# A change to a kernel

A Trainium2 kernel in raw Bass. Each change is traced through the code before it is run; then its result is given, and at the end why.

## The inputs

From the reference program:

~~~python
kernel_name = 'mk_seq_postln_d1_jaxref_r8_9f6494'
_drawn_inputs = setup_inputs
def setup_inputs(seed: int=0):
    np.random.seed(seed)
    _w = jnp.asarray
    def _L0_attn_setup():
        import jax, jax.numpy as jnp
        import numpy as np
        import math
        DIM = 128
        NUM_HEADS = 16
        HEAD_DIM = DIM // NUM_HEADS
        BATCH = 4
        SEQ = 512
        def _feature_map(x, R):
            x = x / math.sqrt(HEAD_DIM)
            proj = jnp.einsum('bhnd,dm->bhnm', x, R)
            sq_norm = jnp.sum(x * x, axis=-1, keepdims=True)
            return jnp.exp(proj - 0.5 * sq_norm)
        key = jax.random.key(seed)
        ks = jax.random.split(key, 10)
        s = 1.0 / math.sqrt(DIM)
        return {'x': jax.random.normal(ks[0], (BATCH, SEQ, DIM), dtype=jnp.float32), 'Wq': jax.random.normal(ks[1], (DIM, DIM), dtype=jnp.float32) * s, 'bq': jax.random.normal(ks[2], (DIM,), dtype=jnp.float32) * 0.01, 'Wk': jax.random.normal(ks[3], (DIM, DIM), dtype=jnp.float32) * s, 'bk': jax.random.normal(ks[4], (DIM,), dtype=jnp.float32) * 0.01, 'Wv': jax.random.normal(ks[5], (DIM, DIM), dtype=jnp.float32) * s, 'bv': jax.random.normal(ks[6], (DIM,), dtype=jnp.float32) * 0.01, 'Wo': jax.random.normal(ks[7], (DIM, DIM), dtype=jnp.float32) * s, 'bo': jax.random.normal(ks[8], (DIM,), dtype=jnp.float32) * 0.01, 'R': jax.random.normal(ks[9], (HEAD_DIM, HEAD_DIM), dtype=jnp.float32) * 0.4}
    _L0_attn_in = _L0_attn_setup()
    def _L0_ffn_setup():
        import jax, jax.numpy as jnp
        import numpy as np
        E, H, I, K = (8, 128, 256, 2)
        B, S = (4, 256)
        key = jax.random.key(seed)
        k1, k2, k3, k4 = jax.random.split(key, 4)
        x = jax.random.normal(k1, (B, S, H), dtype=jnp.float32)
        router_w = jax.random.uniform(k2, (E, H), dtype=jnp.float32, minval=-1.0, maxval=1.0) / np.sqrt(H).astype(np.float32)
        w13 = jax.random.normal(k3, (E, H, 2 * I), dtype=jnp.float32) * 0.02
        w2 = jax.random.normal(k4, (E, I, H), dtype=jnp.float32) * 0.02
        return {'x': x, 'router_w': router_w, 'w13': w13, 'w2': w2}
    _L0_ffn_in = _L0_ffn_setup()
    _d = {'L0_attn_x': _L0_attn_in['x'], 'L0_attn_Wq': _L0_attn_in['Wq'], 'L0_attn_bq': _L0_attn_in['bq'], 'L0_attn_Wk': _L0_attn_in['Wk'], 'L0_attn_bk': _L0_attn_in['bk'], 'L0_attn_Wv': _L0_attn_in['Wv'], 'L0_attn_bv': _L0_attn_in['bv'], 'L0_attn_Wo': _L0_attn_in['Wo'], 'L0_attn_bo': _L0_attn_in['bo'], 'L0_attn_R': _L0_attn_in['R'], 'L0_ffn_router_w': _L0_ffn_in['router_w'], 'L0_ffn_w13': _L0_ffn_in['w13'], 'L0_ffn_w2': _L0_ffn_in['w2']}
    _x0 = _d['L0_attn_x']
    _d['L0_attn_x'] = jax.random.normal(jax.random.fold_in(jax.random.key(seed), 1), (32, 256, 128), dtype=_x0.dtype)
    del _x0
    return _d
def setup_inputs(seed=0):
    import zlib
    import numpy as np
    out = dict(_drawn_inputs(seed))
    spreads = {}
    factors = {'L0_attn_bq': 8.0,
     'L0_attn_bk': 8.0,
     'L0_attn_bo': 8.0,
     'L0_ffn_router_w': 8.0,
     'L0_ffn_w13': 8.0,
     'L0_ffn_w2': 8.0}
    for name, (base, spread) in spreads.items():
        noise = np.random.default_rng([zlib.crc32(name.encode()), seed]).standard_normal(out[name].shape)
        drawn = base * np.exp(spread * noise) if base else spread * noise
        out[name] = jnp.asarray(drawn.astype(out[name].dtype))
    for name, factor in factors.items():
        out[name] = (out[name] * factor).astype(out[name].dtype)
    return out
~~~

## The kernel

This version passes the check below. Parts that the changes do not touch are left out, as marked.

~~~python
from contextlib import ExitStack
import numpy as np
import concourse.bass as bass
from concourse import mybir
ALU = mybir.AluOpType
ACT = mybir.ActivationFunctionType
F32 = mybir.dt.float32
F32R = mybir.dt.float32r
BF16 = mybir.dt.bfloat16
U32 = mybir.dt.uint32
I32 = mybir.dt.int32
AX_X = mybir.AxisListType.X
P = 128
DIM = 128
HEADS = 16
HEAD_DIM = DIM // HEADS
BATCHES, SEQ = 32, 256
TOKENS = BATCHES * SEQ
EXPERTS = 8
INNER = 256
TOP_K = 2
LN_EPS = 1e-5
GT = 4
GROUPS = TOKENS // (GT * P)
TILES = TOKENS // P
HALVES = 2
HALF_GROUPS = GROUPS // HALVES
CONSTANTS = 10
PAYLOAD = 4
ROW = DIM + PAYLOAD
CHOICES = TOP_K * TOKENS
HALF_CHOICES = CHOICES // HALVES
UNROLL = 12
BLOCKS = -(-(HALF_CHOICES // P + EXPERTS - 1) // UNROLL) * UNROLL
REGION = TOKENS // HALVES + P
HALF_ROWS = EXPERTS * REGION + UNROLL * P
FILLS = HALVES * (EXPERTS + UNROLL)
TURNS = HALVES * BLOCKS // UNROLL
LEAD = 4
HALF_PAIRS = HALF_GROUPS // 2
FIRST_PAIRS = TURNS // 2 + 1
def moe_kernel(nc, x, weights_fold, weights_rest, w13, w2, out):
    with ExitStack() as ctx:
        def sb(name, shape, dt=F32):
            return ctx.enter_context(nc.sbuf_tensor(name, shape, dt))
        def bank(name, shape, dt=F32):
            return ctx.enter_context(nc.psum_tensor(name, shape, dt))
        def sem(name):
            return ctx.enter_context(nc.semaphore(name))
        sorted_rows = nc.dram_tensor("sorted_rows", [HALVES * HALF_ROWS, ROW], F32, kind="Internal").ap()
        expert_out = nc.dram_tensor("expert_out", [CHOICES + FILLS * P, DIM], F32, kind="Internal").ap()
# ... lines 52 to 68 left out
        before = sb("before", [P, P], BF16)
# ... lines 70 to 74 left out
        minus_half = sb("minus_half", [P, GT])
# ... lines 76 to 85 left out
        x_all = sb("x_all", [P, TILES, DIM])
# ... lines 87 to 139 left out
        w_diff = sb("w_diff", [P, UNROLL])
        blk_w = sb("blk_w", [P, UNROLL])
        blk_dst = sb("blk_dst", [P, UNROLL], U32)
        pair_in = sb("pair_in", [P, 2, 2, TOP_K, 2 * DIM])
        total = sb("total", [P, 2, GT, DIM])
        stats2 = sb("stats2", [P, 2, GT, 6])
        meanvar2 = sb("meanvar2", [P, 2, GT, 2])
        var_eps2 = sb("var_eps2", [P, 2, GT])
        rstd2 = sb("rstd2", [P, 2, GT])
        shift2 = sb("shift2", [P, 2, GT])
        fin = sb("fin", [P, 2, GT, DIM])
        B = [bank(f"bank{n}", [P, 512]) for n in range(8)]
        fold_in, rest_in, xg_in = sem("fold_in"), sem("rest_in"), sem("xg_in")
        w13_in, w2_in, w13_h, w13_l = sem("w13_in"), sem("w2_in"), sem("w13_h"), sem("w13_l")
# ... lines 154 to 156 left out
        filled = [sem(f"filled{h}") for h in range(HALVES)]
        blk_loaded = [sem(f"blk_loaded{u}") for u in range(UNROLL)]
        blk_stored = [sem(f"blk_stored{u}") for u in range(UNROLL)]
        pair_loaded = [sem("pair_loaded0"), sem("pair_loaded1")]
        fin_stored = [sem("fin_stored0"), sem("fin_stored1")]
        c_pool, c_dve, c_pe, c_act = sem("c_pool"), sem("c_dve"), sem("c_pe"), sem("c_act")
        pe_xT, pe_q, pe_k, pe_v, pe_fq, pe_fk = (sem(n) for n in ("pe_xT", "pe_q", "pe_k", "pe_v", "pe_fq", "pe_fk"))
        pe_kT, pe_kv, pe_att, pe_attT, pe_wo = (sem(n) for n in ("pe_kT", "pe_kv", "pe_att", "pe_attT", "pe_wo"))
# ... lines 165 to 175 left out
        f_add, f_stat, f_mv, f_eps, f_rstd, f_shift, f_fin = (sem(n) for n in ("f_add", "f_stat", "f_mv", "f_eps", "f_rstd", "f_shift", "f_fin"))
        x_tok = x.rearrange("(n h) (p t) d -> n p h t d", n=GROUPS, h=2, t=2)
        def x_group(n):
            return x_all[:, n * GT:(n + 1) * GT, :].rearrange("p (h t) d -> p h t d", h=2)
        def live(g):
            return not isinstance(g, int) or 0 <= g < GROUPS
        def first(g):
            return isinstance(g, int) and g == 0
        def bc(ap, axis, shape):
            return ap.unsqueeze(axis).to_broadcast(shape)
        def constants_stand(eng):
            eng.wait_ge(c_dve, CONSTANTS)
        def known(eng, value):
            return value if isinstance(value, int) else eng.compute_val(value)
# ... lines 190 to 204 left out
        def _(sp):
# ... lines 206 to 225 left out
            def fill(h):
                sp.wait_ge(fill_ready, h + 1)
                for s in scattered:
                    sp.wait_ge(s, (h + 1) * (16 * HALF_CHOICES // P // 2))
                starts = nc.values_load_multi_w_load_instructions(
                    fill_at[0:1, h, :], (mybir.EngineType.SP,), min_val=0, max_val=HALVES * HALF_ROWS - P,
                    skip_runtime_bounds_check_because="a region has a block's rows to spare")[1]
                for e in range(EXPERTS):
                    sp.dma_start(sorted_rows[bass.ds(starts[e], P), :], fill_rows[:, h * EXPERTS + e, :]
                                 ).then_inc(filled[h], 16)
# ... lines 236 to 244 left out
            load_groups(HALF_GROUPS + 5, GROUPS)
            def load_turn(i):
                rows = nc.values_load_multi_w_load_instructions(
                    blk_row[0:1, bass.ds(i * UNROLL, UNROLL)], (mybir.EngineType.SP,),
                    min_val=0, max_val=HALVES * HALF_ROWS - P,
                    skip_runtime_bounds_check_because="a block lies in its expert's region or among the stand-ins")[1]
                for u in range(UNROLL):
                    if not (isinstance(i, int) and i == 0):
                        weighted = known(sp, (i - 1) * UNROLL + u + 1)
                        constants_stand(sp)
                        sp.wait_ge(d_yw, weighted)
                    sp.dma_start(blk_in[:, u, :], sorted_rows[bass.ds(rows[u], P), :]).then_inc(blk_loaded[u], 16)
            sp.wait_ge(dummy_out, 16 * HALVES)
            sp.wait_ge(table_ready, 1)
            sp.wait_ge(filled[0], 16 * EXPERTS)
            load_turn(0)
            fill(1)
            with sp.Fori(1, TURNS // 2) as i:
                load_turn(i)
            sp.wait_ge(table_ready, 2)
            sp.wait_ge(filled[1], 16 * EXPERTS)
            load_turn(TURNS // 2)
            pair = expert_out[0:CHOICES, :].rearrange("(n h p t) d -> n p h (t d)", n=GROUPS, h=2, p=P)
            def load_pairs(m):
                for j in range(2):
                    if not (isinstance(m, int) and m == 0):
                        read = known(sp, 2 * m + j - 1)
                        constants_stand(sp)
                        sp.wait_ge(f_add, read)
                    src = pair[2 * m + j] if isinstance(m, int) else \
                        pair[bass.ds(2 * m + j, 1)].rearrange("n p h e -> (n p) h e")
                    sp.dma_start(pair_in[:, j, :, :, :].rearrange("p h a b -> p h (a b)"), src
                                 ).then_inc(pair_loaded[j], 16)
            load_turn(FIRST_PAIRS)
            for u in range(UNROLL):
                sp.wait_ge(blk_stored[u], 16 * (TURNS // 2))
            load_pairs(0)
            with sp.Fori(1, HALF_PAIRS) as m:
                load_turn(FIRST_PAIRS + m)
                load_pairs(m)
            load_turn(TURNS - 1)
            for u in range(UNROLL):
                sp.wait_ge(blk_stored[u], 16 * TURNS)
            with sp.Fori(HALF_PAIRS, 2 * HALF_PAIRS) as m:
                load_pairs(m)
            for j in range(2):
                sp.wait_ge(fin_stored[j], 16 * (GROUPS // 2))
        @block.gpsimd
        def _(pool):
            nc.gpsimd.memset(ident[:, :], 0.0).then_inc(c_pool, 1)
            nc.gpsimd.memset(before[:, :], 1.0).then_inc(c_pool, 1)
            nc.gpsimd.memset(head_mask[:, :, :], 1.0).then_inc(c_pool, 1)
            nc.gpsimd.memset(ones_b[:, :], 1.0)
            nc.gpsimd.memset(minus_half[:, :], -0.5)
            nc.gpsimd.memset(ones8[:, :], 1.0)
            nc.gpsimd.memset(bo_split[:, :, :], 0.0)
            pool.wait_ge(c_pool, 3)
            nc.gpsimd.affine_select(out=ident[:, :], in_=ident[:, :], compare_op=ALU.not_equal, fill=1.0,
                                    base=0, pattern=[[-1, P]], channel_multiplier=1).then_inc(c_pool, 1)
# ... lines 304 to 322 left out
            def turn(i, h, par):
                c, d = i - 2, i - 3
                def scatter(t, k):
                    pool.indirect_dma_start(
                        out=sorted_rows[:, :],
                        out_offset=bass.IndirectOffsetOnAxis(
                            ap=slots[:, 1 - par, t, k:k + 1], axis=0),
                        in_=rows_now[:, 1 - par, t, :],
                        in_offset=None).then_inc(scattered[1 - par], 16)
                if live(c):
                    pool.wait_ge(dv_eps, c + 1)
                    nc.gpsimd.tensor_tensor(rstd[:, :], var_eps[:, :], minus_half[:, :], ALU.pow).then_inc(pl_rstd, 1)
                if live(d):
                    ready = known(pool, d + 1)
                    constants_stand(pool)
                    pool.wait_ge(dv_slot, ready)
                    pool.wait_ge(dv_pay, ready)
                    for t in range(GT):
                        scatter(t, 0)
                        scatter(t, 1)
            pool.wait_ge(c_dve, CONSTANTS)
            stage_a_turns(pool, turn)
            def inverse_std(j, m):
                pool.wait_ge(f_eps, 2 * m + j + 1)
                nc.gpsimd.tensor_tensor(rstd2[:, j, :], var_eps2[:, j, :], minus_half[:, :],
                                        ALU.pow).then_inc(f_rstd, 1)
            def store_turn(i, m=None):
                for u in range(UNROLL):
                    if m is not None and u in (4, 8):
                        inverse_std(u // 4 - 1, m)
                    read = known(pool, i * 2 + (1 if u < UNROLL // 2 else 2))
                    weighted = known(pool, i * UNROLL + u + 1)
                    constants_stand(pool)
                    pool.wait_ge(d_pay, read)
                    pool.wait_ge(d_yw, weighted)
                    pool.indirect_dma_start(
                        out=expert_out[:, :],
                        out_offset=bass.IndirectOffsetOnAxis(ap=blk_dst[:, u:u + 1], axis=0),
                        in_=blk_out[:, u, :], in_offset=None).then_inc(blk_stored[u], 16)
            with pool.Fori(0, FIRST_PAIRS) as i:
                store_turn(i)
            with pool.Fori(0, HALF_PAIRS) as m:
                store_turn(m + FIRST_PAIRS, m)
            store_turn(TURNS - 1)
            with pool.Fori(HALF_PAIRS, 2 * HALF_PAIRS) as m:
                inverse_std(0, m)
                inverse_std(1, m)
        @block.scalar
        def _(act):
            act.wait_ge(c_pe, 2)
            nc.scalar.activation(wqrT[:, :], B[0][:, 0:P], ACT.Copy).then_inc(c_act, 1)
            nc.scalar.activation(wkrT[:, :], B[1][:, 0:P], ACT.Copy).then_inc(c_act, 1)
            nc.scalar.activation(bqr[:, :], B[0][:, P:P + 1], ACT.Copy).then_inc(c_act, 1)
            nc.scalar.activation(bkr[:, :], B[1][:, P:P + 1], ACT.Copy).then_inc(c_act, 1)
            act.wait_ge(rest_in, 16)
            nc.scalar.activation(router_s[:, :], router_in, ACT.Copy, scale=2.0).then_inc(c_act, 1)
            act.wait_ge(c_act, 5)
            def round_weights(experts):
                for e in experts:
                    nc.scalar.activation(w13_hi[:, e, :], w13_s[:, e, :], ACT.Copy, scale=2.0).then_inc(w13_h, 1)
            def turn(i, h, par):
                n, a, b, c = i + 1, i, i - 1, i - 2
# ... lines 385 to 424 left out
                if isinstance(i, int) and 0 <= i < 4:
                    act.wait_ge(w13_in, 16)
                    round_weights(range(i * EXPERTS // 4, (i + 1) * EXPERTS // 4))
            stage_a_turns(act, turn)
            def silu(j, u):
                act.wait_ge(d_h, j + 1)
                nc.scalar.activation(silu_g[:, u % 2, :], B[u % 2][:, 0:INNER], ACT.Silu).then_inc(d_silu, 1)
            def hidden_out(j, u):
                act.wait_ge(d_hT, j + 1)
                nc.scalar.activation(hiddenT[:, u % 2, :], B[2 + u % 2][:, 0:INNER], ACT.Copy).then_inc(d_hTc, 1)
            def round_x(j, u):
                act.wait_ge(d_xT, j + 1)
                nc.scalar.activation(blk_xT_hi[:, u % 2, :], B[4 + u % 2][:, 0:P], ACT.Copy).then_inc(d_xTh, 1)
            out_v = out.rearrange("(n h) (p t) d -> n p h t d", n=GROUPS, h=2, t=2)
            def finish(j, m):
                g = 2 * m + j
                act.wait_ge(f_shift, g + 1)
                if not (isinstance(m, int) and m == 0):
                    act.wait_ge(fin_stored[j], 16 * m)
                for t in range(GT):
                    st = nc.scalar.activation(fin[:, j, t, :], total[:, j, t, :], ACT.Identity,
                                              bias=shift2[:, j, t:t + 1], scale=rstd2[:, j, t:t + 1])
                st.then_inc(f_fin, 1)
                act.wait_ge(f_fin, g + 1)
                dst = out_v[g] if isinstance(g, int) else out_v[bass.ds(g, 1)].rearrange("n p h t d -> (n p) h t d")
                act.dma_start(dst, fin[:, j, :, :].rearrange("p (h t) d -> p h t d", h=2)).then_inc(fin_stored[j], 16)
            def expert_turn(i, start, end, m=None):
                if start:
                    round_x(0, 0)
                    round_x(1, 1)
                for u in range(UNROLL):
                    j = i * UNROLL + u
                    silu(j, u)
                    if not (end and u >= UNROLL - 2):
                        round_x(j + 2, u)
                    if not (start and u == 0):
                        hidden_out(j - 1, (u - 1) % 2)
                    if m is not None and u in (UNROLL - 3, UNROLL - 1):
                        finish((u - UNROLL + 3) // 2, m)
            expert_turn(0, True, False)
            with act.Fori(1, FIRST_PAIRS) as i:
                expert_turn(i, False, False)
            expert_turn(FIRST_PAIRS, False, False, 0)
            with act.Fori(1, HALF_PAIRS) as m:
                expert_turn(m + FIRST_PAIRS, False, False, m)
            expert_turn(TURNS - 1, False, True)
            hidden_out(TURNS * UNROLL - 1, 1)
            with act.Fori(HALF_PAIRS, 2 * HALF_PAIRS) as m:
                finish(0, m)
                finish(1, m)
        @block.vector
        def _(dve):
            dve.wait_ge(c_pool, 8)
            hm = head_mask[:, :, :].rearrange("p h d -> p (h d)")
            nc.vector.tensor_scalar(neg_half_sum[:, :], hm, -0.5 / HEAD_DIM, None, ALU.mult).then_inc(c_dve, 1)
            nc.vector.tensor_copy(iota_e[:, :], iota_ei[:, :]).then_inc(c_dve, 1)
            nc.vector.tensor_copy(tok2_f[:, :], tok2_i[:, :]).then_inc(c_dve, 1)
# ... lines 482 to 484 left out
            nc.vector.tensor_copy(place[:, 0, GT, :], region_i[:, 0, :]).then_inc(c_dve, 1)
            nc.vector.tensor_copy(place[:, HALF_GROUPS + 1, GT, :], region_i[:, 1, :]).then_inc(c_dve, 1)
            nc.vector.tensor_copy(kv_den[:, 0, DIM:DIM + HEADS], head_mask[:, :, 0]).then_inc(c_dve, 1)
            nc.vector.tensor_copy(kv_den[:, 1, DIM:DIM + HEADS], head_mask[:, :, 0]).then_inc(c_dve, 1)
# ... lines 489 to 506 left out
            def turn(i, h, par):
# ... lines 508 to 574 left out
                if live(c):
# ... lines 576 to 594 left out
                    nc.vector.tensor_tensor(either[:, :, :], chosen[:, 0, :, :], chosen[:, 1, :, :],
                                            ALU.add).then_inc(dv_both, 1)
                    dve.wait_ge(ac_exp8, c + 1)
                    nc.vector.tensor_reduce(sum8[:, :], exp8[:, :, :], AX_X, ALU.add).then_inc(dv_sum, 1)
                    dve.wait_ge(dv_sum, c + 1)
                    nc.vector.tensor_scalar(wden[:, :], sum8[:, :], 1e-6, 1.0, ALU.mult, ALU.add).then_inc(dv_wd, 1)
                    dve.wait_ge(dv_wd, c + 1)
                    nc.vector.tensor_tensor(wden2[:, :], wden[:, :], exp8[:, :, 1], ALU.add).then_inc(dv_wd2, 1)
                    pay = rows_now[:, par, :, :]
                    nc.vector.tensor_copy(pay[:, :, DIM:DIM + 1], tok2_f[:, bass.ds(c * GT, GT)].unsqueeze(2))
# ... lines 605 to 607 left out
                    dve.wait_ge(dv_w1, c + 1)
                    nc.vector.scalar_tensor_tensor(pay[:, :, DIM + 3:DIM + 4], exp8[:, :, 1:2], -1.0,
                                                   pay[:, :, DIM + 2:DIM + 3], ALU.add, ALU.mult).then_inc(dv_pay, 1)
                if isinstance(d, int) and d > 0 and d % HALF_GROUPS == HALF_GROUPS - 1:
                    table(h)
                if isinstance(i, int) and 0 <= i < 4:
                    for e in range(i * EXPERTS // 4, (i + 1) * EXPERTS // 4):
                        dve.wait_ge(w13_h, e + 1)
                        nc.vector.scalar_tensor_tensor(w13_lo[:, e, :], w13_s[:, e, :], 2.0,
                                                       w13_hi[:, e, :].bitcast(F32),
                                                       ALU.mult, ALU.subtract).then_inc(w13_l, 1)
            def table(h):
                n = 9 * h
                ends = place[:, (h + 1) * (HALF_GROUPS + 1) - 1, GT, :]
                nc.vector.tensor_copy(fill_at[:, h, :], ends).then_inc(fill_ready, 1)
                nc.vector.tensor_tensor(count_f[:, :], ends, region_f[:, h, :], ALU.subtract).then_inc(tb, 1)
                dve.wait_ge(tb, n + 1)
                nc.vector.tensor_scalar(count_i[:, :], count_f[:, :], float(P - 1), None, ALU.add).then_inc(tb, 1)
                dve.wait_ge(tb, n + 2)
                nc.vector.tensor_scalar(nblk_i[:, :], count_i[:, :], P.bit_length() - 1, None,
                                        ALU.arith_shift_right).then_inc(tb, 1)
                dve.wait_ge(tb, n + 3)
                nc.vector.tensor_copy(nblk_f[:, :], nblk_i[:, :]).then_inc(tb, 1)
                dve.wait_ge(tb, n + 4)
                nc.vector.tensor_tensor_scan(end_f[:, :], ones8[:, :], nblk_f[:, :], 0.0,
                                             ALU.mult, ALU.add).then_inc(tb, 1)
                nc.vector.tensor_scalar(skip_f[:, :], nblk_f[:, :], -float(P), float(REGION),
                                        ALU.mult, ALU.add).then_inc(tb, 1)
                dve.wait_ge(tb, n + 6)
                shape = [P, BLOCKS, EXPERTS]
                nc.vector.tensor_tensor(past[:, :, :], bc(end_f[:, :], 1, shape), bc(blk_f[:, :], 2, shape),
                                        ALU.is_le).then_inc(tb, 1)
                dve.wait_ge(tb, n + 7)
                nc.vector.tensor_tensor(past_skip[:, :, :], past[:, :, :], bc(skip_f[:, :], 1, shape),
                                        ALU.mult).then_inc(tb, 1)
                mine = slice(h * BLOCKS, (h + 1) * BLOCKS)
                nc.vector.tensor_reduce(blk_expert[:, mine], past[:, :, :], AX_X, ALU.add)
                dve.wait_ge(tb, n + 8)
                nc.vector.tensor_reduce(blk_skip[:, :], past_skip[:, :, :], AX_X, ALU.add).then_inc(tb, 1)
                dve.wait_ge(tb, n + 9)
                nc.vector.tensor_scalar(blk_expert_i[:, LEAD + h * BLOCKS:LEAD + (h + 1) * BLOCKS], blk_expert[:, mine], float(EXPERTS - 1), None, ALU.min)
                nc.vector.tensor_tensor(blk_row[:, mine], blk_skip[:, :], blk_row_f[:, h, :],
                                        ALU.add).then_inc(table_ready, 1)
            stage_a_turns(dve, turn)
            def xT_copy(j, u):
                dve.wait_ge(d_xTh, j + 1)
                nc.vector.tensor_tensor(blk_xT_lo[:, u % 2, :], B[4 + u % 2][:, 0:P],
                                        blk_xT_hi[:, u % 2, :].bitcast(F32), ALU.subtract).then_inc(d_xTc, 1)
            def gate_up(j, u):
                dve.wait_ge(d_silu, j + 1)
                nc.vector.tensor_tensor(hidden[:, u % 2, :], silu_g[:, u % 2, :], B[u % 2][:, INNER:2 * INNER],
                                        ALU.mult).then_inc(d_mul, 1)
            def weigh(j, u, again):
                dve.wait_ge(d_y, j + 1)
                if again is not None:
                    dve.wait_ge(blk_stored[u], again)
                nc.vector.scalar_tensor_tensor(blk_out[:, u, :], B[6 + u % 2][:, 0:DIM], blk_w[:, u:u + 1],
                                               blk_in[:, u, 0:DIM], ALU.mult, ALU.add).then_inc(d_yw, 1)
            def payload(i, part, start):
                s = slice(part * UNROLL // 2, (part + 1) * UNROLL // 2)
                for u in range(s.start, s.stop):
                    dve.wait_ge(blk_loaded[u], 16 * (i + 1))
                    if not start:
                        dve.wait_ge(blk_stored[u], 16 * i)
                nc.vector.tensor_tensor(is_second[:, s], blk_in[:, s, DIM + 1],
                                        blk_expert[:, bass.ds(i * UNROLL + s.start, UNROLL // 2)],
                                        ALU.is_equal).then_inc(d_chain, 1)
                dve.wait_ge(d_chain, (i * 2 + part) * 2 + 1)
                nc.vector.tensor_tensor(w_diff[:, s], is_second[:, s], blk_in[:, s, DIM + 3],
                                        ALU.mult).then_inc(d_chain, 1)
                nc.vector.tensor_tensor(blk_dst[:, s], is_second[:, s], blk_in[:, s, DIM], ALU.add)
                dve.wait_ge(d_chain, (i * 2 + part) * 2 + 2)
                nc.vector.tensor_tensor(blk_w[:, s], w_diff[:, s], blk_in[:, s, DIM + 2],
                                        ALU.add).then_inc(d_pay, 1)
            def pair_sum(j, m):
                g = 2 * m + j
                dve.wait_ge(pair_loaded[j], 16 * (m + 1))
                if not (isinstance(m, int) and m == 0):
                    dve.wait_ge(f_fin, g - 1)
                pr = pair_in[:, j, :, :, :].rearrange("p h t (k d) -> p (h t) k d", k=TOP_K)
                nc.vector.tensor_tensor(total[:, j, :, :], pr[:, :, 0, :], pr[:, :, 1, :], ALU.add).then_inc(f_add, 1)
            def pair_stats(j, m):
                dve.wait_ge(f_add, 2 * m + j + 1)
                for t in range(GT):
                    st = nc.vector.bn_stats(stats2[:, j, t, :], total[:, j, t, :])
                st.then_inc(f_stat, 1)
            def pair_var(j, m):
                g = 2 * m + j
                constants_stand(dve)
                dve.wait_ge(f_stat, g + 1)
                for t in range(GT):
                    st = nc.vector.bn_aggr(meanvar2[:, j, t, :], stats2[:, j, t, :])
                st.then_inc(f_mv, 1)
                dve.wait_ge(f_mv, g + 1)
                nc.vector.tensor_scalar(var_eps2[:, j, :], meanvar2[:, j, :, 1], LN_EPS, None,
                                        ALU.add).then_inc(f_eps, 1)
            def pair_shift(j, m):
                dve.wait_ge(f_rstd, 2 * m + j + 1)
                nc.vector.scalar_tensor_tensor(shift2[:, j, :], meanvar2[:, j, :, 0], -1.0, rstd2[:, j, :],
                                               ALU.mult, ALU.mult).then_inc(f_shift, 1)
            steps_of_turn = {1: (pair_sum, 0), 2: (pair_stats, 0), 3: (pair_var, 0), 4: (pair_sum, 1),
                             5: (pair_stats, 1), 6: (pair_var, 1), 8: (pair_shift, 0), 10: (pair_shift, 1)}
            def expert_turn(i, start, end, m=None):
                if start:
                    xT_copy(0, 0)
                    xT_copy(1, 1)
                for u in range(UNROLL):
                    j = i * UNROLL + u
                    if not (start and u < 2):
                        su = (u - 2) % UNROLL
                        again = None if (start or (u < 2 and isinstance(i, int) and i == 1)) else \
                            (16 * i if u >= 2 else 16 * (i - 1))
                        if su == 0:
                            dve.wait_ge(d_pay, 2 * i + 1)
                        elif su == UNROLL // 2:
                            dve.wait_ge(d_pay, 2 * i + 2)
                        weigh(j - 2, su, again)
                    gate_up(j, u)
                    if not (end and u >= UNROLL - 2):
                        xT_copy(j + 2, u)
                    if u == 1:
                        payload(i, 0, start)
                    if u == 1 + UNROLL // 2:
                        payload(i, 1, start)
                    if m is not None and u in steps_of_turn:
                        step, which = steps_of_turn[u]
                        step(which, m)
            expert_turn(0, True, False)
            expert_turn(1, False, False)
            with dve.Fori(2, FIRST_PAIRS) as i:
# ... lines 738 to 741 left out
            expert_turn(TURNS - 1, False, True)
            weigh(TURNS * UNROLL - 2, UNROLL - 2, 16 * (TURNS - 1))
            weigh(TURNS * UNROLL - 1, UNROLL - 1, 16 * (TURNS - 1))
            def pair_turn(m, start):
                pair_sum(0, m)
                pair_stats(0, m)
                if not start:
                    pair_shift(1, m - 1)
                pair_var(0, m)
                pair_sum(1, m)
                pair_stats(1, m)
                pair_shift(0, m)
                pair_var(1, m)
            pair_turn(HALF_PAIRS, True)
            with dve.Fori(HALF_PAIRS + 1, 2 * HALF_PAIRS) as m:
                pair_turn(m, False)
            pair_shift(1, 2 * HALF_PAIRS - 1)
        @block.tensor
        def _(pe):
            pe.wait_ge(c_dve, 11)
            nc.tensor.matmul(B[0][:, 0:P], wq_s[:, :], blk_r[:, :], start=True, stop=True)
            nc.tensor.matmul(B[0][:, P:P + 1], blk_r[:, :], bq_s[:, :], start=True, stop=True).then_inc(c_pe, 1)
            nc.tensor.matmul(B[1][:, 0:P], wk_s[:, :], blk_r[:, :], start=True, stop=True)
            nc.tensor.matmul(B[1][:, P:P + 1], blk_r[:, :], bk_s[:, :], start=True, stop=True).then_inc(c_pe, 1)
            pe.wait_ge(c_act, 5)
            pe.wait_ge(c_dve, 17)
# ... lines 768 to 863 left out
            def experts_of(lo, count):
                return nc.values_load_multi_w_load_instructions(
                    blk_expert_i[0:1, bass.ds(lo + LEAD, count)], (mybir.EngineType.PE,),
                    min_val=0, max_val=EXPERTS - 1,
                    skip_runtime_bounds_check_because="the table holds a count of experts, at most the last")[1]
            def xT_blk(i, u, start):
                j = i * UNROLL + u
                pe.wait_ge(blk_loaded[u], 16 * (i + 1))
                if not start:
                    pe.wait_ge(d_xTc, j - 1)
                nc.tensor.transpose(B[4 + u % 2][:, 0:P], blk_in[:, u, 0:DIM], ident[:, :]).then_inc(d_xT, 1)
# ... lines 875 to 884 left out
            def hidT(j, u, start):
                pe.wait_ge(d_mul, j + 1)
                if not start:
                    pe.wait_ge(d_hTc, j - 1)
                for c in range(2):
                    mm = nc.tensor.transpose(B[2 + u % 2][:, c * P:(c + 1) * P], hidden[:, u % 2, c * P:(c + 1) * P],
                                             ident[:, :])
                mm.then_inc(d_hT, 1)
            def down(j, u, e, start):
                pe.wait_ge(d_hTc, j + 1)
                if not start:
                    pe.wait_ge(d_yw, j - 1)
                for c in range(2):
                    mm = nc.tensor.matmul(B[6 + u % 2][:, 0:DIM], hiddenT[:, u % 2, c * P:(c + 1) * P],
                                          w2_s[:, bass.ds(e, 1), c, :].rearrange("p a d -> p (a d)"),
                                          start=(c == 0), stop=(c == 1))
                mm.then_inc(d_y, 1)
            def expert_turn(i, start, end):
                if start:
                    es = dict(zip(range(UNROLL), experts_of(0, UNROLL)))
                    xT_blk(0, 0, True)
                    xT_blk(0, 1, True)
                else:
                    es = dict(zip(range(-LEAD, UNROLL), experts_of(i * UNROLL - LEAD, LEAD + UNROLL)))
                for u in range(UNROLL):
                    j = i * UNROLL + u
                    up(j, u, es[u], start and u < 2)
                    if not (start and u < 2):
                        down(j - 2, u, es[u - 2], start and u < 4)
                    if u < UNROLL - 2:
                        xT_blk(i, u + 2, False)
                    elif not end:
                        xT_blk(i + 1, u + 2 - UNROLL, False)
                    if not (start and u == 0):
                        hidT(j - 1, u + 1, start and u < 3)
            pe.wait_ge(w13_l, EXPERTS)
            pe.wait_ge(w2_in, 16)
            pe.wait_ge(table_ready, 1)
            expert_turn(0, True, False)
# ... lines 924 to 928 left out
            expert_turn(TURNS - 1, False, True)
            last = TURNS * UNROLL - 1
            el = experts_of(last - 3, 4)[2:]
            down(last - 1, 0, el[0], False)
            hidT(last, 1, False)
            down(last, 1, el[1], False)
def kernel(**inputs):
    import numpy as _np
# ... lines 937 to 956 left out
    for name, a in laid.items():
        a = _np.ascontiguousarray(a)
        arrays[f"in_{name}"] = a
        args.append(nc.dram_tensor(f"in_{name}", a.shape, _mybir.dt.from_np(a.dtype), kind="ExternalInput").ap())
    args.append(nc.dram_tensor("out_0", (BATCHES, SEQ, DIM), _mybir.dt.float32, kind="ExternalOutput").ap())
# ... lines 962 to 965 left out
~~~

## The check

Each version is built for the chip and then run in the instruction-level simulator with its race detector on. The run must end, and the outputs must be finite and agree with the reference within bounds. A version can fail by a data race, a semaphore race, a deadlock, NaN or inf, wrong values, a read of memory that it has not written, or a refusal by the build. The simulator fills memory that was never written with NaN and refuses most reads of bytes that still belong to an earlier tile.

## Change 1, to the kernel above

~~~diff
--- before.py
+++ after.py
@@ -38,6 +38,7 @@
 TURNS = HALVES * BLOCKS // UNROLL
 LEAD = 4
 HALF_PAIRS = HALF_GROUPS // 2
+QUADS = HALF_GROUPS // 4
 FIRST_PAIRS = TURNS // 2 + 1
 def moe_kernel(nc, x, weights_fold, weights_rest, w13, w2, out):
     with ExitStack() as ctx:
@@ -140,14 +141,12 @@
         w_diff = sb("w_diff", [P, UNROLL])
         blk_w = sb("blk_w", [P, UNROLL])
         blk_dst = sb("blk_dst", [P, UNROLL], U32)
-        pair_in = sb("pair_in", [P, 2, 2, TOP_K, 2 * DIM])
-        total = sb("total", [P, 2, GT, DIM])
-        stats2 = sb("stats2", [P, 2, GT, 6])
-        meanvar2 = sb("meanvar2", [P, 2, GT, 2])
-        var_eps2 = sb("var_eps2", [P, 2, GT])
-        rstd2 = sb("rstd2", [P, 2, GT])
-        shift2 = sb("shift2", [P, 2, GT])
-        fin = sb("fin", [P, 2, GT, DIM])
+        pair_in = sb("pair_in", [P, 4, 2, TOP_K, 2 * DIM])
+        stats2 = sb("stats2", [P, 4, GT, 6])
+        meanvar2 = sb("meanvar2", [P, 4, GT, 2])
+        var_eps2 = sb("var_eps2", [P, 4, GT])
+        rstd2 = sb("rstd2", [P, 4, GT])
+        shift2 = sb("shift2", [P, 4, GT])
         B = [bank(f"bank{n}", [P, 512]) for n in range(8)]
         fold_in, rest_in, xg_in = sem("fold_in"), sem("rest_in"), sem("xg_in")
         w13_in, w2_in, w13_h, w13_l = sem("w13_in"), sem("w2_in"), sem("w13_h"), sem("w13_l")
@@ -157,8 +156,8 @@
         filled = [sem(f"filled{h}") for h in range(HALVES)]
         blk_loaded = [sem(f"blk_loaded{u}") for u in range(UNROLL)]
         blk_stored = [sem(f"blk_stored{u}") for u in range(UNROLL)]
-        pair_loaded = [sem("pair_loaded0"), sem("pair_loaded1")]
-        fin_stored = [sem("fin_stored0"), sem("fin_stored1")]
+        pair_loaded = [sem(f"pair_loaded{b}") for b in range(4)]
+        out_stored = sem("out_stored")
         c_pool, c_dve, c_pe, c_act = sem("c_pool"), sem("c_dve"), sem("c_pe"), sem("c_act")
         pe_xT, pe_q, pe_k, pe_v, pe_fq, pe_fk = (sem(n) for n in ("pe_xT", "pe_q", "pe_k", "pe_v", "pe_fq", "pe_fk"))
         pe_kT, pe_kv, pe_att, pe_attT, pe_wo = (sem(n) for n in ("pe_kT", "pe_kv", "pe_att", "pe_attT", "pe_wo"))
@@ -258,37 +257,40 @@
             sp.wait_ge(table_ready, 1)
             sp.wait_ge(filled[0], 16 * EXPERTS)
             load_turn(0)
+            with sp.Fori(1, 3) as i:
+                load_turn(i)
             fill(1)
-            with sp.Fori(1, TURNS // 2) as i:
+            with sp.Fori(3, TURNS // 2) as i:
                 load_turn(i)
             sp.wait_ge(table_ready, 2)
             sp.wait_ge(filled[1], 16 * EXPERTS)
             load_turn(TURNS // 2)
             pair = expert_out[0:CHOICES, :].rearrange("(n h p t) d -> n p h (t d)", n=GROUPS, h=2, p=P)
-            def load_pairs(m):
-                for j in range(2):
-                    if not (isinstance(m, int) and m == 0):
-                        read = known(sp, 2 * m + j - 1)
-                        constants_stand(sp)
-                        sp.wait_ge(f_add, read)
-                    src = pair[2 * m + j] if isinstance(m, int) else \
-                        pair[bass.ds(2 * m + j, 1)].rearrange("n p h e -> (n p) h e")
-                    sp.dma_start(pair_in[:, j, :, :, :].rearrange("p h a b -> p h (a b)"), src
-                                 ).then_inc(pair_loaded[j], 16)
+            def load_pair(b, g, again):
+                if again is not None:
+                    read = known(sp, again)
+                    constants_stand(sp)
+                    sp.wait_ge(f_add, read)
+                src = pair[g] if isinstance(g, int) else \
+                    pair[bass.ds(g, 1)].rearrange("n p h e -> (n p) h e")
+                sp.dma_start(pair_in[:, b, :, :, :].rearrange("p h a b -> p h (a b)"), src
+                             ).then_inc(pair_loaded[b], 16)
             load_turn(FIRST_PAIRS)
             for u in range(UNROLL):
                 sp.wait_ge(blk_stored[u], 16 * (TURNS // 2))
-            load_pairs(0)
+            load_pair(0, 0, None)
+            load_pair(1, 1, None)
             with sp.Fori(1, HALF_PAIRS) as m:
                 load_turn(FIRST_PAIRS + m)
-                load_pairs(m)
+                load_pair(0, 2 * m, 2 * m - 1)
+                load_pair(1, 2 * m + 1, 2 * m)
             load_turn(TURNS - 1)
             for u in range(UNROLL):
                 sp.wait_ge(blk_stored[u], 16 * TURNS)
-            with sp.Fori(HALF_PAIRS, 2 * HALF_PAIRS) as m:
-                load_pairs(m)
-            for j in range(2):
-                sp.wait_ge(fin_stored[j], 16 * (GROUPS // 2))
+            with sp.Fori(QUADS, 2 * QUADS) as q:
+                for b in range(4):
+                    load_pair(b, 4 * q + b, 4 * q + b - 3 if b < 2 else 4 * q + b - 5)
+            sp.wait_ge(out_stored, 16 * GROUPS)
         @block.gpsimd
         def _(pool):
             nc.gpsimd.memset(ident[:, :], 0.0).then_inc(c_pool, 1)
@@ -342,14 +344,14 @@
                         scatter(t, 1)
             pool.wait_ge(c_dve, CONSTANTS)
             stage_a_turns(pool, turn)
-            def inverse_std(j, m):
-                pool.wait_ge(f_eps, 2 * m + j + 1)
-                nc.gpsimd.tensor_tensor(rstd2[:, j, :], var_eps2[:, j, :], minus_half[:, :],
+            def inverse_std(b, g):
+                pool.wait_ge(f_eps, g + 1)
+                nc.gpsimd.tensor_tensor(rstd2[:, b, :], var_eps2[:, b, :], minus_half[:, :],
                                         ALU.pow).then_inc(f_rstd, 1)
             def store_turn(i, m=None):
                 for u in range(UNROLL):
                     if m is not None and u in (4, 8):
-                        inverse_std(u // 4 - 1, m)
+                        inverse_std(u // 4 - 1, 2 * m + u // 4 - 1)
                     read = known(pool, i * 2 + (1 if u < UNROLL // 2 else 2))
                     weighted = known(pool, i * UNROLL + u + 1)
                     constants_stand(pool)
@@ -364,9 +366,9 @@
             with pool.Fori(0, HALF_PAIRS) as m:
                 store_turn(m + FIRST_PAIRS, m)
             store_turn(TURNS - 1)
-            with pool.Fori(HALF_PAIRS, 2 * HALF_PAIRS) as m:
-                inverse_std(0, m)
-                inverse_std(1, m)
+            with pool.Fori(QUADS, 2 * QUADS) as q:
+                for b in range(4):
+                    inverse_std(b, 4 * q + b)
         @block.scalar
         def _(act):
             act.wait_ge(c_pe, 2)
@@ -436,18 +438,17 @@
                 act.wait_ge(d_xT, j + 1)
                 nc.scalar.activation(blk_xT_hi[:, u % 2, :], B[4 + u % 2][:, 0:P], ACT.Copy).then_inc(d_xTh, 1)
             out_v = out.rearrange("(n h) (p t) d -> n p h t d", n=GROUPS, h=2, t=2)
-            def finish(j, m):
-                g = 2 * m + j
+            def finish(b, g):
+                constants_stand(act)
                 act.wait_ge(f_shift, g + 1)
-                if not (isinstance(m, int) and m == 0):
-                    act.wait_ge(fin_stored[j], 16 * m)
+                mine = x_all[:, bass.ds(g * GT, GT), :]
                 for t in range(GT):
-                    st = nc.scalar.activation(fin[:, j, t, :], total[:, j, t, :], ACT.Identity,
-                                              bias=shift2[:, j, t:t + 1], scale=rstd2[:, j, t:t + 1])
+                    st = nc.scalar.activation(mine[:, t, :], mine[:, t, :], ACT.Identity,
+                                              bias=shift2[:, b, t:t + 1], scale=rstd2[:, b, t:t + 1])
                 st.then_inc(f_fin, 1)
                 act.wait_ge(f_fin, g + 1)
                 dst = out_v[g] if isinstance(g, int) else out_v[bass.ds(g, 1)].rearrange("n p h t d -> (n p) h t d")
-                act.dma_start(dst, fin[:, j, :, :].rearrange("p (h t) d -> p h t d", h=2)).then_inc(fin_stored[j], 16)
+                act.dma_start(dst, mine.rearrange("p (h t) d -> p h t d", h=2)).then_inc(out_stored, 16)
             def expert_turn(i, start, end, m=None):
                 if start:
                     round_x(0, 0)
@@ -460,7 +461,8 @@
                     if not (start and u == 0):
                         hidden_out(j - 1, (u - 1) % 2)
                     if m is not None and u in (UNROLL - 3, UNROLL - 1):
-                        finish((u - UNROLL + 3) // 2, m)
+                        which = (u - UNROLL + 3) // 2
+                        finish(which, 2 * m + which)
             expert_turn(0, True, False)
             with act.Fori(1, FIRST_PAIRS) as i:
                 expert_turn(i, False, False)
@@ -469,9 +471,9 @@
                 expert_turn(m + FIRST_PAIRS, False, False, m)
             expert_turn(TURNS - 1, False, True)
             hidden_out(TURNS * UNROLL - 1, 1)
-            with act.Fori(HALF_PAIRS, 2 * HALF_PAIRS) as m:
-                finish(0, m)
-                finish(1, m)
+            with act.Fori(QUADS, 2 * QUADS) as q:
+                for b in range(4):
+                    finish(b, 4 * q + b)
         @block.vector
         def _(dve):
             dve.wait_ge(c_pool, 8)
@@ -608,15 +610,16 @@
                     dve.wait_ge(dv_w1, c + 1)
                     nc.vector.scalar_tensor_tensor(pay[:, :, DIM + 3:DIM + 4], exp8[:, :, 1:2], -1.0,
                                                    pay[:, :, DIM + 2:DIM + 3], ALU.add, ALU.mult).then_inc(dv_pay, 1)
-                if isinstance(d, int) and d > 0 and d % HALF_GROUPS == HALF_GROUPS - 1:
-                    table(h)
+                if isinstance(d, int) and d == HALF_GROUPS - 1:
+                    table_counts(0)
+                    table_blocks(0)
                 if isinstance(i, int) and 0 <= i < 4:
                     for e in range(i * EXPERTS // 4, (i + 1) * EXPERTS // 4):
                         dve.wait_ge(w13_h, e + 1)
                         nc.vector.scalar_tensor_tensor(w13_lo[:, e, :], w13_s[:, e, :], 2.0,
                                                        w13_hi[:, e, :].bitcast(F32),
                                                        ALU.mult, ALU.subtract).then_inc(w13_l, 1)
-            def table(h):
+            def table_counts(h):
                 n = 9 * h
                 ends = place[:, (h + 1) * (HALF_GROUPS + 1) - 1, GT, :]
                 nc.vector.tensor_copy(fill_at[:, h, :], ends).then_inc(fill_ready, 1)
@@ -633,6 +636,8 @@
                                              ALU.mult, ALU.add).then_inc(tb, 1)
                 nc.vector.tensor_scalar(skip_f[:, :], nblk_f[:, :], -float(P), float(REGION),
                                         ALU.mult, ALU.add).then_inc(tb, 1)
+            def table_blocks(h):
+                n = 9 * h
                 dve.wait_ge(tb, n + 6)
                 shape = [P, BLOCKS, EXPERTS]
                 nc.vector.tensor_tensor(past[:, :, :], bc(end_f[:, :], 1, shape), bc(blk_f[:, :], 2, shape),
@@ -679,40 +684,40 @@
                 dve.wait_ge(d_chain, (i * 2 + part) * 2 + 2)
                 nc.vector.tensor_tensor(blk_w[:, s], w_diff[:, s], blk_in[:, s, DIM + 2],
                                         ALU.add).then_inc(d_pay, 1)
-            def pair_sum(j, m):
-                g = 2 * m + j
-                dve.wait_ge(pair_loaded[j], 16 * (m + 1))
-                if not (isinstance(m, int) and m == 0):
-                    dve.wait_ge(f_fin, g - 1)
-                pr = pair_in[:, j, :, :, :].rearrange("p h t (k d) -> p (h t) k d", k=TOP_K)
-                nc.vector.tensor_tensor(total[:, j, :, :], pr[:, :, 0, :], pr[:, :, 1, :], ALU.add).then_inc(f_add, 1)
-            def pair_stats(j, m):
-                dve.wait_ge(f_add, 2 * m + j + 1)
+            def pair_sum(b, g, loads):
+                dve.wait_ge(pair_loaded[b], 16 * loads)
+                pr = pair_in[:, b, :, :, :].rearrange("p h t (k d) -> p (h t) k d", k=TOP_K)
+                nc.vector.tensor_tensor(x_all[:, bass.ds(g * GT, GT), :], pr[:, :, 0, :], pr[:, :, 1, :],
+                                        ALU.add).then_inc(f_add, 1)
+            def pair_stats(b, g):
+                constants_stand(dve)
+                dve.wait_ge(f_add, g + 1)
+                mine = x_all[:, bass.ds(g * GT, GT), :]
                 for t in range(GT):
-                    st = nc.vector.bn_stats(stats2[:, j, t, :], total[:, j, t, :])
+                    st = nc.vector.bn_stats(stats2[:, b, t, :], mine[:, t, :])
                 st.then_inc(f_stat, 1)
-            def pair_var(j, m):
-                g = 2 * m + j
+            def pair_var(b, g):
                 constants_stand(dve)
                 dve.wait_ge(f_stat, g + 1)
                 for t in range(GT):
-                    st = nc.vector.bn_aggr(meanvar2[:, j, t, :], stats2[:, j, t, :])
+                    st = nc.vector.bn_aggr(meanvar2[:, b, t, :], stats2[:, b, t, :])
                 st.then_inc(f_mv, 1)
                 dve.wait_ge(f_mv, g + 1)
-                nc.vector.tensor_scalar(var_eps2[:, j, :], meanvar2[:, j, :, 1], LN_EPS, None,
+                nc.vector.tensor_scalar(var_eps2[:, b, :], meanvar2[:, b, :, 1], LN_EPS, None,
                                         ALU.add).then_inc(f_eps, 1)
-            def pair_shift(j, m):
-                dve.wait_ge(f_rstd, 2 * m + j + 1)
-                nc.vector.scalar_tensor_tensor(shift2[:, j, :], meanvar2[:, j, :, 0], -1.0, rstd2[:, j, :],
+            def pair_shift(b, g):
+                dve.wait_ge(f_rstd, g + 1)
+                nc.vector.scalar_tensor_tensor(shift2[:, b, :], meanvar2[:, b, :, 0], -1.0, rstd2[:, b, :],
                                                ALU.mult, ALU.mult).then_inc(f_shift, 1)
-            steps_of_turn = {1: (pair_sum, 0), 2: (pair_stats, 0), 3: (pair_var, 0), 4: (pair_sum, 1),
-                             5: (pair_stats, 1), 6: (pair_var, 1), 8: (pair_shift, 0), 10: (pair_shift, 1)}
             def expert_turn(i, start, end, m=None):
                 if start:
                     xT_copy(0, 0)
                     xT_copy(1, 1)
                 for u in range(UNROLL):
                     j = i * UNROLL + u
+                    gate_up(j, u)
+                    if not (end and u >= UNROLL - 2):
+                        xT_copy(j + 2, u)
                     if not (start and u < 2):
                         su = (u - 2) % UNROLL
                         again = None if (start or (u < 2 and isinstance(i, int) and i == 1)) else \
@@ -722,16 +727,26 @@
                         elif su == UNROLL // 2:
                             dve.wait_ge(d_pay, 2 * i + 2)
                         weigh(j - 2, su, again)
-                    gate_up(j, u)
-                    if not (end and u >= UNROLL - 2):
-                        xT_copy(j + 2, u)
                     if u == 1:
                         payload(i, 0, start)
                     if u == 1 + UNROLL // 2:
                         payload(i, 1, start)
-                    if m is not None and u in steps_of_turn:
-                        step, which = steps_of_turn[u]
-                        step(which, m)
+                    if u == 3 and isinstance(i, int) and i == 1:
+                        table_counts(1)
+                    if u == 5 and isinstance(i, int) and i == 1:
+                        table_blocks(1)
+                    if m is not None:
+                        b = 0 if u < 4 else 1
+                        g = 2 * m + b
+                        if u in (1, 4):
+                            pair_sum(b, g, m + 1)
+                        if u in (2, 5):
+                            pair_stats(b, g)
+                        if u in (3, 6):
+                            pair_var(b, g)
+                        if u in (8, 10):
+                            b = (u - 8) // 2
+                            pair_shift(b, 2 * m + b)
             expert_turn(0, True, False)
             expert_turn(1, False, False)
             with dve.Fori(2, FIRST_PAIRS) as i:
@@ -742,20 +757,18 @@
             expert_turn(TURNS - 1, False, True)
             weigh(TURNS * UNROLL - 2, UNROLL - 2, 16 * (TURNS - 1))
             weigh(TURNS * UNROLL - 1, UNROLL - 1, 16 * (TURNS - 1))
-            def pair_turn(m, start):
-                pair_sum(0, m)
-                pair_stats(0, m)
-                if not start:
-                    pair_shift(1, m - 1)
-                pair_var(0, m)
-                pair_sum(1, m)
-                pair_stats(1, m)
-                pair_shift(0, m)
-                pair_var(1, m)
-            pair_turn(HALF_PAIRS, True)
-            with dve.Fori(HALF_PAIRS + 1, 2 * HALF_PAIRS) as m:
-                pair_turn(m, False)
-            pair_shift(1, 2 * HALF_PAIRS - 1)
+            def quad_turn(q, start):
+                for b in range(4):
+                    g = 4 * q + b
+                    pair_sum(b, g, HALF_PAIRS + q - QUADS + 1 if b < 2 else q - QUADS + 1)
+                    pair_stats(b, g)
+                    if not (start and b == 0):
+                        pair_shift((b - 1) % 4, g - 1)
+                    pair_var(b, g)
+            quad_turn(QUADS, True)
+            with dve.Fori(QUADS + 1, 2 * QUADS) as q:
+                quad_turn(q, False)
+            pair_shift(3, GROUPS - 1)
         @block.tensor
         def _(pe):
             pe.wait_ge(c_dve, 11)
@@ -909,14 +922,14 @@
                 for u in range(UNROLL):
                     j = i * UNROLL + u
                     up(j, u, es[u], start and u < 2)
-                    if not (start and u < 2):
-                        down(j - 2, u, es[u - 2], start and u < 4)
                     if u < UNROLL - 2:
                         xT_blk(i, u + 2, False)
                     elif not end:
                         xT_blk(i + 1, u + 2 - UNROLL, False)
                     if not (start and u == 0):
                         hidT(j - 1, u + 1, start and u < 3)
+                    if not (start and u < 2):
+                        down(j - 2, u, es[u - 2], start and u < 4)
             pe.wait_ge(w13_l, EXPERTS)
             pe.wait_ge(w2_in, 16)
             pe.wait_ge(table_ready, 1)
@@ -929,8 +942,8 @@
             expert_turn(TURNS - 1, False, True)
             last = TURNS * UNROLL - 1
             el = experts_of(last - 3, 4)[2:]
+            hidT(last, 1, False)
             down(last - 1, 0, el[0], False)
-            hidT(last, 1, False)
             down(last, 1, el[1], False)
 def kernel(**inputs):
     import numpy as _np
~~~

### Trace

1. Hunks in order.
- `QUADS = HALF_GROUPS // 4` is new.
- `pair_in`, `stats2`, `meanvar2`, `var_eps2`, `rstd2`, `shift2` go to four slots. `total` and `fin` go.
- `pair_loaded` becomes four semaphores. `out_stored` replaces `fin_stored`.
- SP: turns 1 and 2 are loaded before `fill(1)`. `load_pair(b, g, again)` replaces `load_pairs`. The tail loops over `q`.
- Pool: `inverse_std(b, g)`, with a quad tail.
- ACT: `finish(b, g)` works in place in `x_all` and drops its store wait. Quad tail.
- DVE: the table is split in two, and its second half moves into expert turn 1. `pair_sum` writes `x_all` and drops its wait on `f_fin`. `weigh` moves after `gate_up` and `xT_copy`. `quad_turn` is new.
- PE: `down` moves after `xT_blk` and `hidT`, and at the very end `hidT(last)` precedes `down(last - 1)`.

2. Numbers. HALF_CHOICES is 8192, so BLOCKS is ceil(71/12)*12 = 72, TURNS is 12 and FIRST_PAIRS 7. GROUPS is 16, HALF_GROUPS 8, HALF_PAIRS 4, QUADS 2. Groups 0 to 7 run in turns 7 to 10, and groups 8 to 15 in q = 2 and 3. SBUF: `pair_in` grows by 8 KiB per partition, while `total` and `fin` give back 4 KiB each, so growth is tiny.

3. Does the PE reorder overwrite something? PE turn j is up(j), xT_blk(j+2), hidT(j-1), down(j-2). `hidden_out(j-1)` writes the `hiddenT` slot that down(j-3) read. It waits on `d_hT` from hidT(j-1), issued after down(j-3), and matmuls complete in order (the Trainium skill, TensorE page). hidT(j-1) into B[2 + ...] waits `d_hTc` at j-2, which is hidden_out(j-3). down(j-2) waits `d_yw` at j-3, which is weigh(j-4), the last reader of that bank. All three hold.

4. Can the new orders lock? DVE at j needs silu(j), which needs up(j); xT_copy(j+2) needs xT_blk(j+2). The load for block j+2 needs `d_yw` at j-9, reached long before. down(j-2) needs hidden_out(j-2), in ACT turn j-1. down(j-2) also needs weigh(j-4), in DVE turn j-2. `payload(1, 1)` at u = 7 needs the slot 11 load, which waits `d_yw` at 12; weigh(11) runs at turn 1, u = 1. No cycle appears. The waits inside `up` are left out.

5. The moved table. `fill(1)` waits `fill_ready` at 2, which `table_counts(1)` raises at DVE turn 1, u = 3. SP gets there after load_turn(2), whose last wait is `d_yw` at 24, reached in DVE turn 2. DVE needs only turns 0 to 2 loaded by then. Outside `table_blocks(1)` itself, `blk_expert` columns from 72 are first read in turn 6. SP waits `table_ready` at 2 before load_turn(6). The PE loops between are left out. Step counts n = 9 for `tb` continue from 9, since `table_blocks(0)` ended there.

6. `x_all` as result buffer. pair_sum(g) writes group g after turn 7 begins, when stage A has passed through DVE, Pool and SP. Each group's slice is written by pair_sum, read by stats, rewritten by ACT after `f_shift` at g+1, then stored after `f_fin`. No later group uses that slice, so dropping the store wait costs nothing there. `out_stored` is awaited only at its full 256.

7. Loading counts. Slots 0 and 1 carry four loads each in the first phase; at q = 2 `pair_sum` waits for 5*16, at q = 3 for 6*16. Slots 2 and 3 wait 16, then 32. These agree with the loads.

8. Which read does each reload wait for? At q = 2, slot 0 takes group 8 with `again` = 5, though group 6 was its last reader (7 needed). SP has, however, waited every `blk_stored[u]` at 16*TURNS; that follows the turn 11 weighs, which follow DVE's own wait of `f_add` at 8. Covered. Slots 2 and 3 are fresh at q = 2.

9. At q = 3: slot 0, group 12, waits 9, and group 8's read raises `f_add` to 9. Slot 1, group 13, waits 10, matching group 9. Slot 2 takes group 14 with `again` = `4 * q + b - 5` = 9, whereas its reader is pair_sum(10), which raises `f_add` to 11. Slot 3 takes group 15 with `again` = 10, whereas its reader pair_sum(11) raises it to 12. Does anything else delay SP? Between the b = 1 load and these there is no other wait. So once `f_add` is 10, the DMA of group 14 goes out into `pair_in[:, 2]`, with the read for group 10 unordered against it.

10. The same reload also goes out without a completed wait on `pair_loaded[2]` for group 10's load. Two DMAs on one queue are not ordered in completion (the Trainium skill, DMA page), so the two writes of slot 2 are unordered, and the wait at 16 could be met by mixed increments. The memory conflict stands at the write itself, before the later load's completion increments.

11. What did the removed `dve.wait_ge(f_fin, g - 1)` protect besides `total`? `rstd2[:, b]` and `shift2[:, b]` are read by ACT in `finish`. In the first phase finish(0, 2m) and finish(1, 2m+1) precede the next turn's silu in ACT order, and DVE's gate_up waits that silu, so reuse is ordered; turn 11 does this for groups 8 and 9. In the quad tail no silu remains. Pool's inverse_std(0, 12) waits `f_eps` at 13, and DVE's pair_shift(0, 12) waits `f_rstd` at 13. Neither chain includes `f_fin`, which only ACT itself awaits. So `rstd2[:, 0]` and `shift2[:, 0]` for group 12 are rewritten while finish(8) may still read them. It is a second conflict of the same kind.

12. Weighing. The build has no evident objection, and the turns before the tail are ordered. In the tail, at q = 3, the reload of slots 2 and 3 waits two reads too few on every schedule, and the reuse of `rstd2` and `shift2` lacks any wait on ACT. Values may well come out right by timing, but the ordering is absent. The forecast is a data race, first on `pair_in` slot 2; a semaphore race on `pair_loaded[2]` is the nearest alternative.

Verdict before the run: it fails with a data race (chance of passing: 4 in 100).

### Result

The version failed with a data race.

~~~text
RaceCondition: Single-core race (core 0)
WRITE(pair_in) without proper synchronization with prior op WRITE(pair_in) that updates pair_loaded2 to 16, but this WRITE only waited on pair_loaded2 >= 0. Both are SDMA packets (numbered per (queue, engine) ring, over the whole run, in the order their producers registered them): prior is packets on HWDGE queue of SP (qSPDynamicHW) engines 0,1,2,3,4,5,6,7,8,9,10,11,12,13,14,15 (#208 on engine 0); current is packets on HWDGE queue of SP (qSPDynamicHW) engines 0,1,2,3,4,5,6,7,8,9,10,11,12,13,14,15 (#212 on engine 0): same ring (engine 0), but no packet from #208 up to (not including) #212 carri [cut]
Prior Instruction I-1192 :  SP DMACopy out=[dt.float32@pair_in_set+2048:[[4096, 128], [512, 2], [1, 512]], R64[SP_bcreg0_lo:SP_bcreg0_hi]] in=[dt.float32@expert_out_set:R[SP_tmp_1190][[512, 128], [65536, 2], [1, 512]], R64[SP_bcreg0_lo:SP_bcreg0_hi]] queue=qSPDynamicHW mode=Copy oob_is_err=True cce_op=AluOpType.bypass single_packet=False ant_dge_precooked=True  update:S[pair_loaded2]+=16
Current Instruction I-1192 :  SP DMACopy out=[dt.float32@pair_in_set+2048:[[4096, 128], [512, 2], [1, 512]], R64[SP_bcreg0_lo:SP_bcreg0_hi]] in=[dt.float32@expert_out_set:R[SP_tmp_1190][[512, 128], [65536, 2], [1, 512]], R64[SP_bcreg0_lo:SP_bcreg0_hi]] queue=qSPDynamicHW mode=Copy oob_is_err=True cce_op=AluOpType.bypass single_packet=False ant_dge_precooked=True  update:S[pair_loaded2]+=16
~~~

## Trying a fix

Step 9's fault: the message's two writes to slot 2, #208 and #212 on engine 0, are the loads of groups 10 and 14; `pair_loaded2 >= 0` reflects the wait ending at `f_add` 10. Slots 2 and 3 need 11 and 12. Step 11's missing `f_fin` wait also needs mending.

~~~diff
--- before.py
+++ after.py
@@ -290,5 +290,5 @@
             with sp.Fori(QUADS, 2 * QUADS) as q:
                 for b in range(4):
-                    load_pair(b, 4 * q + b, 4 * q + b - 3 if b < 2 else 4 * q + b - 5)
+                    load_pair(b, 4 * q + b, 4 * q + b - 3)
             sp.wait_ge(out_stored, 16 * GROUPS)
         @block.gpsimd
@@ -369,4 +369,6 @@
             with pool.Fori(QUADS, 2 * QUADS) as q:
                 for b in range(4):
+                    constants_stand(pool)
+                    pool.wait_ge(f_fin, 4 * q + b - 3)
                     inverse_std(b, 4 * q + b)
         @block.scalar
~~~

At q = 3 each reload now follows its slot's last sum, which itself follows the earlier load's counted wait. Pool follows finish(g - 4) before rewriting `rstd2`, and `f_rstd` carries that order to `shift2`. At q = 2 the new waits ask at most 8 of `f_add` and `f_fin`, already due from turns 7 to 10. Finish(8) needs nothing of group 12, so no cycle appears. A further hidden fault in the tail is the remaining risk, and looks small. Chance of passing: 90 in 100.

The patched version passed the check.

The run confirms the patched version in the simulator only, since it was not run on a chip. Waits of 11 and 12 cure the fault for groups 14 and 15, and the `f_fin` wait on Pool orders the tail's reuse of `rstd2` and `shift2`; neither hunk was tested alone. Given up is any reload or `inverse_std` ahead of those readers. A wait on `f_fin` in DVE before `pair_var` raises `f_eps` would also have served.

## Why change 1 failed

The deciding rule is in the Trainium skill's DMA page: two DMAs on one queue are not ordered in completion, and a semaphore shared by two DMAs in flight can be filled by both. A chip could therefore be harmed: group 14 may overwrite group 10 before it is summed, or the two writes may mix (not run). The passing kernel's `read = known(sp, 2 * m + j - 1)` counted through the slot's last reader.

For `rstd2` and `shift2` the rule is that engines run in parallel and synchronize only through semaphores. Before the change, `dve.wait_ge(f_fin, g - 1)` in `pair_sum` made every later rewrite of a slot follow ACT's read.

The trace in hindsight. Step 9 decided it, and step 10 reached the very pair of loads that the message names. Step 8 holds as well: the patched version leaves the short counts of slots 0 and 1 at q = 2 and passes. Step 11's second fault is not shown by the message; it rests on the code, and the patched version orders it by having Pool wait for `finish` of the group that last used the slot. Steps 4 and 5 left out the waits inside `up` and the PE loops; the failing run shows only that it got as far as the tail, and the patched version keeps those orders and passes.

To carry over. When a buffer ring changes depth, recompute each reload's wait from the group that last read that slot, per slot and per phase; a shorter count is safe where an earlier wait on the same engine already covers that read, as in step 8. Check also that this wait implies the slot's previous DMA has landed, since sharing a queue does not order the two. When a wait is dropped with one buffer, look for the other buffers that it protected.
